# A change to a kernel

A Trainium2 kernel in raw Bass for eight cores. Each change is traced through the code before it is run; then its result is given, and at the end why.

## The inputs

From the reference program:

~~~python
kernel_name = 'mk_seq_postln_d1_jaxref_2048_0b6d9c'
~~~

The reference program's inputs, by name, type and shape, before any split over the cores:

~~~text
L0_attn_x: float32 [4, 2048, 2048]
L0_attn_w_q: float32 [2048, 2048]
L0_attn_w_k: float32 [2048, 2048]
L0_attn_w_v: float32 [2048, 2048]
L0_attn_w_o: float32 [2048, 2048]
L0_attn_gate: float32 [1]
L0_attn_memories: float32 [4, 2048, 2048]
L0_attn_memory_norms: float32 [4, 2048]
L0_ffn_w_up: float32 [4096, 2048]
L0_ffn_w_down: float32 [2048, 4096]
~~~

## The kernel

This version passes the check below. Parts that the changes do not touch are left out, as marked.

~~~python
import math
import numpy as np
import ml_dtypes
from contextlib import ExitStack
import concourse.bass as bass
import concourse.mybir as mybir
from concourse.bass_utils import run_bass_kernel_spmd
F32 = mybir.dt.float32
BF16 = mybir.dt.bfloat16
F8 = mybir.dt.float8e4
ALU = mybir.AluOpType
AX = mybir.AxisListType
AF = mybir.ActivationFunctionType
BF = ml_dtypes.bfloat16
D = 2048
S = 2048
M4 = 4
DI = 4096
NCK = 16
NCI = 32
OWN = 1024
CH = 512
ATT_SCALE = float(128) ** -0.5
LN_EPS = 1e-5
MAGIC = 12582912.0
ATT_EPS = 1e-6
Q_EPS = 1e-5
NB8 = 8
QUNITS = ([(oc, 0) for oc in range(4)] + [(oc, 1) for oc in range(4)]
          + [(oc, lc) for oc in range(4, NCK) for lc in (0, 1)]
          + [(oc, lc) for oc in range(NCK) for lc in (2, 3)])
NQ = len(QUNITS)
NPAIR = 8
NSTEP = 16 * NPAIR
MAG_Q, MAG_KV = 48, 14
SUM_STEP, THR_STEP, PIECE_STEP, LAST_PAIR = 45, 47, 50, 112
FIRST_MEM = {123: [0], 124: [1], 125: [2], 126: [3], 127: [4], 128: [5], 129: [6, 7]}
def beside(step):
    p, t = divmod(step, 16)
    if step >= NSTEP or (t >= 8 and p == NPAIR - 1):
        return [("m", 0, ss) for ss in FIRST_MEM.get(step, [])]
    return [("v", p, t), ("v", p, 8 + t)] if t < 8 else [("k", p + 1, t - 8)]
def cell_order():
    cells = [("k", 0, n) for n in range(8)]
    for step in range(NSTEP + 2):
        cells += beside(step)
        if step % 2 and step >= 3:
            cells.append(("o", (step - 3) // 2, 0))
        if step in (SUM_STEP, THR_STEP):
            cells.append(("w", step, 0))
    return {c: i for i, c in enumerate(cells)}
CELL = cell_order()
NA, NP = 30, 64
def build_program():
    nc = bass.Bass("TRN2", target_bir_lowering=False)
    dt = nc.dram_tensor
    xB = dt("xB", [4 * 128, NCK * CH], F32, kind="ExternalInput")
    x_own = dt("x_own", [OWN, D], F32, kind="ExternalInput")
    wqB = dt("wqB", [NCK * 128, NCK * 128], F32, kind="ExternalInput")
    wkB = dt("wkB", [8 * 128, NCK * 256], F32, kind="ExternalInput")
    wvB = dt("wvB", [8 * 128, NCK * 256], F32, kind="ExternalInput")
    woB = dt("woB", [4 * 128, NCK * CH], F32, kind="ExternalInput")
    memB = dt("memB", [16 * 128, NCK * CH], F32, kind="ExternalInput")
    mnB = dt("mnB", [128, NCK * M4], F32, kind="ExternalInput")
    wupB = dt("wupB", [8 * 128, NCK * CH], F32, kind="ExternalInput")
    wdnB = dt("wdnB", [4 * 128, NCI * CH], F32, kind="ExternalInput")
    gate = dt("gate", [1, 1], F32, kind="ExternalInput")
    maskc = dt("maskc", [128, 256], BF16, kind="ExternalInput")
    identb = dt("identb", [128, 128], BF16, kind="ExternalInput")
    ident4 = dt("ident4", [4, 4], F32, kind="ExternalInput")
    onesrf = dt("onesrf", [1, 128], F32, kind="ExternalInput")
    onescf = dt("onescf", [128, 1], F32, kind="ExternalInput")
    out = dt("out", [OWN, D], F32, kind="ExternalOutput")
    wup8 = dt("wup8", [8 * 128, NCK * CH], F8, kind="Internal")
    wdn8 = dt("wdn8", [4 * 128, NCI * CH], F8, kind="Internal")
    x2d = dt("x2d", [OWN, D], F32, kind="Internal")
    sigd = dt("sigd", [NCK * 128, OWN], BF16, kind="Internal")
    root = ExitStack()
    with root:
        def sem(name):
            return root.enter_context(nc.semaphore(name))
        base = (int(nc.sbuf_base) + 31) // 32 * 32
        def tile(name, parts, cols, dtype, at):
            return nc.alloc_sbuf_tensor_at(name, [parts, cols], dtype, offset=base + at)
        idb = tile("idb", 128, 128, BF16, 212544)
        onerf = tile("onerf", 1, 128, F32, 212000)
        onecf = tile("onecf", 128, 1, F32, 211968)
        gb = tile("gb", 128, 2, F32, 211680)
        wtilb = tile("wtilb", 128, M4, F32, 211648)
        coefb = tile("coefb", 128, 8 * M4, F32, 211520)
        rr = tile("rr", 1, 16, F32, 211456)
        swpart = tile("swpart", 128, 128, F32, 210816)
        swr = tile("swr", 1, 8, F32, 210464)
        mntf = tile("mntf", 128, NCK * M4, F32, 210176)
        mntb = tile("mntb", 128, NCK * M4, BF16, 210048)
        xTb = tile("xTb", 128, NCK * S, BF16, 0)
        wq = [tile("wq%d" % i, 128, NCK * 128, BF16, (131072 if i < 8 else 32768) + 4096 * i) for i in range(NCK)]
        qT = tile("qT", 128, NCK * OWN, BF16, 98304)
        lsT = tile("lsT", 128, NCK * OWN, BF16, 98304)
        qneg = [tile("qneg0", 128, CH, F32, 176128), tile("qneg1", 128, CH, F32, 178176)]
        qexp = [tile("qexp0", 128, CH, F32, 180224), tile("qexp1", 128, CH, F32, 182272)]
        sig = [tile("sig%d" % i, 128, CH, BF16, 184320 + 1024 * i) for i in range(3)]
        maskb = tile("maskb", 128, 256, BF16, 187392)
        nmax = tile("nmax", 128, 4, F32, 187904)
        den = tile("den", 128, 4, F32, 187936)
        rden = tile("rden", 128, 4, F32, 187968)
        sbar = tile("sbar", 128, NQ, F32, 188000)
        sbarF = tile("sbarF", 128, NCK, F32, 188256)
        id4 = tile("id4", 4, 4, F32, 188320)
        swst = [tile("swst%d" % i, 128, 1024, F32, 188416 + 4096 * i) for i in range(4)]
        rawT = tile("rawT", 4, OWN, F32, 204800)
        kw = tile("kw", 128, NCK * 256, BF16, 131072)
        vw = tile("vw", 128, NCK * 256, BF16, 139264)
        kT = [tile("kT0", 128, 2 * S, BF16, 147456), tile("kT1", 128, 2 * S, BF16, 65536)]
        vv = [tile("vv0", 128, 16 * 256, BF16, 155648), tile("vv1", 128, 16 * 256, BF16, 73728)]
        pt = [tile("pt0", 128, 16 * 256, BF16, 81920), tile("pt1", 128, 16 * 256, BF16, 90112)]
        pp = [tile("pp%d" % i, 128, S, BF16, 163840 + 4096 * i) for i in range(3)]
        sigT = tile("sigT", 128, NCK * OWN, BF16, 131072)
        ring = (0, 16384, 32768, 188416)
        memt = [tile("mem%d" % i, 128, NCK * CH, BF16, at) for i, at in enumerate(ring)]
        acc = [tile("acc0", 128, 8 * CH, F32, 49152), tile("acc1", 128, 8 * CH, F32, 81920)]
        mtok = tile("mtok", 128, 8 * CH, BF16, 65536)
        wstA = [tile("wstA0", 128, 2048, F32, 188416), tile("wstA1", 128, 2048, F32, 196608)]
        wstM = [tile("wstM0", 128, 2048, F32, 163840), tile("wstM1", 128, 2048, F32, 73728)]
        tnb = tile("tnb", 128, 2048, BF16, 176128)
        tout = [tile("tout0", 128, 2048, F8, 180224), tile("tout1", 128, 2048, F8, 182272)]
        wos = [tile("wos%d" % i, 128, NCK * CH, BF16, 16384 * i) for i in range(4)]
        yb = [tile("yb0", 128, D, F32, 180224), tile("yb1", 128, D, F32, 188416)]
        mag = tile("mag", 128, D, F32, 196608)
        xq = tile("xq", 128, D, BF16, 204800)
        xqT = tile("xqT", 128, 8 * D, BF16, 65536)
        wup = [tile("wup%d" % j, 128, NCK * CH, F8, 131072 + 8192 * j if j < 6 else 98304 + 8192 * (j - 6))
               for j in range(8)]
        wdn = [tile("wdn%d" % u, 128, NCI * CH, F8, at) for u, at in enumerate((65536, 81920, 114688, 98304))]
        rA, rB, rC = (tile("r%d" % i, 128, DI, BF16, at) for i, at in enumerate((57344, 180224, 188416)))
        rbuf = [rA, rB, rC, rB, rC, rB, rC, rB]
        sq = [tile("sq0", 128, 1024, F32, 196608), tile("sq1", 128, 1024, F32, 200704)]
        rq = [tile("rq0", 128, 1024, BF16, 204800), tile("rq1", 128, 1024, BF16, 206848)]
        rqT = [tile("rqT%d" % ss, 128, DI, BF16, 8192 * ss) for ss in range(8)]
        yd = [tile("yd%d" % i, 128, D, F32, 131072 + 8192 * i) for i in range(4)]
        magc = tile("magc", 128, 1, F32, 208896)
        sw4 = tile("sw4", 128, 4, F32, 208928)
        swupb, swdnb, thrup, thrdn = (sw4[:, i:i + 1] for i in range(4))
        st1 = tile("st1", 128, 48, F32, 209056)
        mv1 = tile("mv1", 128, 16, F32, 209248)
        mv2 = tile("mv2", 128, 16, F32, 209312)
        pm = tile("pm", 128, 16, F32, 209376)
        c8 = [tile("c8_%d" % i, 128, 8, F32, 209440 + 32 * i) for i in range(17)]
        (ve1, sd1, rs1, nb1, mx1, qs1, f1, rm2, hm2, ih2, s2c, hh2, f2, ve2, sd2, rs2, nb2) = c8
        ps_all = root.enter_context(nc.psum_tensor("ps_all", [128, 4096], F32))
        ps = [ps_all[:, i * 512:(i + 1) * 512] for i in range(8)]
        psb_all = ps_all.bitcast(BF16)
        psb = [psb_all[:, i * 1024:(i + 1) * 1024] for i in range(8)]
        v_own, s_own = sem("v_own"), sem("s_own")
        owned = {"v": 0, "s": 0}
        def vset(ins):
            owned["v"] += 1
            ins.then_inc(v_own, 1)
            nc.vector.wait_ge(v_own, owned["v"])
        def sset(ins):
            owned["s"] += 1
            ins.then_inc(s_own, 1)
            nc.scalar.wait_ge(s_own, owned["s"])
# ... lines 164 to 169 left out
        mem_in = [sem("mem_in%d" % i) for i in range(4)]
        q_mm, q_cp, q_ev, q_relu, q_exp, raw_mm, raw_v = (
            sem(n) for n in ("q_mm", "q_cp", "q_ev", "q_relu", "q_exp", "raw_mm", "raw_v"))
        sig_st = [sem("sig_st%d" % i) for i in range(3)]
        s_mm, mx_v, p_s, n_v, tb_mm, pt_ev = (
            sem(n) for n in ("s_mm", "mx_v", "p_s", "n_v", "tb_mm", "pt_ev"))
# ... lines 176 to 197 left out
        WO, UP, DN = 0, 32, 96
        def bank_of(c):
            return 2 + c % 6
        def piece(i):
            if i < 32:
                j, c = divmod(i, 4)
                return wup8, wupB, j, c * 2048
            u, c = divmod(i - 32, 8)
            return wdn8, wdnB, u, c * 2048
        def pieces_m(i):
            return NA + max(0, min(NP - NA, (NP - NA) * (i - 4) // 96))
        def mem_slot(k):
            return k % 4 if k else 3
        def mem_full(k):
            return 16 * 4 * len([i for i in range(k + 1) if mem_slot(i) == mem_slot(k)])
        areas, last_in, before = [], {0: -1, 1: -1}, []
        for step in range(NSTEP):
            j = step % 8
            area = (0, 1) if j >= 4 else (step % 2,)
            areas.append(area)
            before.append(max(last_in[a] for a in area))
            for a in area:
                last_in[a] = step
        def scores(step):
            n = 128 * (step % 8 + 1)
            if len(areas[step]) == 2:
                return ps_all[:, 0:2048].rearrange("p (w c) -> p w c", w=2)[:, :, 0:n]
            a = areas[step][0] * 1024
            return ps_all[:, a:a + 1024].rearrange("p (w c) -> p w c", w=2)[:, :, 0:n]
        pieces_of, piece_end = [], []
        for step in range(NSTEP):
            blocks = 2 * (step % 8 + 1)
            first = piece_end[-1] if piece_end else 0
            todo = [(s0, min(s0 + 8, blocks)) for s0 in range(0, blocks, 8)]
            pieces_of.append([(first + i, s0, s1) for i, (s0, s1) in enumerate(todo)])
            piece_end.append(first + len(todo))
        def pool_program(g):
            def chunk(lc):
                for dq in range(4):
                    g.dma_start(xTb[:, lc * 8192 + dq * 2048: lc * 8192 + (dq + 1) * 2048],
                                xB.ap()[lc * 128:(lc + 1) * 128, dq * 2048:(dq + 1) * 2048]
                                ).then_inc(x_in[lc] if lc else x0_in[dq], 16)
            def query_weights(oc):
                g.dma_start(wq[oc][:], wqB.ap()[oc * 128:(oc + 1) * 128, :]).then_inc(wq_in[oc], 16)
            query_weights(0)
            chunk(0)
            for oc in range(1, 4):
                query_weights(oc)
            g.dma_start(mntb[:], mnB.ap()).then_inc(mn_in, 16)
            chunk(1)
            for oc in range(4, NCK):
                query_weights(oc)
            chunk(2)
            chunk(3)
            for p in range(NPAIR):
                if p:
                    g.wait_ge(ac_mm, CELL["k", p - 1, 7] + 1)
                else:
                    g.wait_ge(q_mm, 32 + 4)
                g.dma_start(kw[:], wkB.ap()[p * 128:(p + 1) * 128, :]).then_inc(k_in, 16)
                if p:
                    g.wait_ge(ac_mm, CELL["v", p - 1, 15] + 1)
                else:
                    g.wait_ge(q_mm, 32 + 8)
                g.dma_start(vw[:], wvB.ap()[p * 128:(p + 1) * 128, :]).then_inc(v_in, 16)
            def memory(k):
                for dq in range(4):
                    g.dma_start(memt[mem_slot(k)][:, dq * 2048:(dq + 1) * 2048],
                                memB.ap()[k * 128:(k + 1) * 128, dq * 2048:(dq + 1) * 2048]
                                ).then_inc(mem_in[mem_slot(k)], 16)
            def sigma(dcs):
                for dc in dcs:
                    g.dma_start(sigT[:, dc * OWN:(dc + 1) * OWN], sigd.ap()[dc * 128:(dc + 1) * 128, :]
                                ).then_inc(sig_in, 16)
            g.wait_ge(th_v, NA)
            memory(0)
            for i in range(3):
                g.wait_ge(sig_st[i], 16 * len(range(i, 32, 3)))
            g.wait_ge(ac_mm, CELL["k", 7, 7] + 1)
            sigma(range(0, 4))
            g.wait_ge(s_mm, LAST_PAIR)
            sigma(range(8, 12))
            g.wait_ge(ac_mm, CELL["o", 55, 0] + 1)
            sigma(range(12, 16))
            g.wait_ge(ac_mm, CELL["v", 7, 15] + 1)
            sigma(range(4, 8))
            for k in range(1, 16):
                if k == 3:
                    g.wait_ge(ac_mm, CELL["m", 0, 7] + 1)
                elif k >= 5:
                    g.wait_ge(m_mm, 8 * (k - 4))
                memory(k)
            for ht in range(4):
                g.wait_ge(m_mm, (8 * 12, 8 * 13, 8 * 14, 8 * 14)[ht])
                if ht == 3:
                    g.wait_ge(m_ev, 24)
                for dq in range(4):
                    g.dma_start(wos[ht][:, dq * 2048:(dq + 1) * 2048],
                                woB.ap()[ht * 128:(ht + 1) * 128, dq * 2048:(dq + 1) * 2048]
                                ).then_inc(wo_in[ht], 16)
            g.wait_ge(th_v, NP)
            g.wait_ge(wt_st[0], 16 * (NP // 2))
            g.wait_ge(wt_st[1], 16 * (NP // 2))
            for b in range(2):
                if b:
                    g.wait_ge(m_mm, 120)
                g.dma_start(yb[b][:], x_own.ap()[b * 128:(b + 1) * 128, :]).then_inc(xr_in[b], 16)
            for j in range(6):
                g.dma_start(wup[j][:], wup8.ap()[j * 128:(j + 1) * 128, :]).then_inc(wu_in[j], 16)
            def keep(b):
                g.wait_ge(x2_s, b + 1)
                g.dma_start(x2d.ap()[b * 128:(b + 1) * 128, :], yb[b % 2][:]).then_inc(x2_st[b % 2], 16)
            for b in range(6):
                keep(b)
                g.wait_ge(x2_st[b % 2], 16 * (b // 2 + 1))
                g.wait_ge(mag_s, b + 1)
                g.dma_start(yb[b % 2][:], x_own.ap()[(b + 2) * 128:(b + 3) * 128, :]).then_inc(xr_in[b % 2], 16)
            keep(6)
            g.wait_ge(cell_mm, UP)
            for j in (6, 7):
                g.dma_start(wup[j][:], wup8.ap()[j * 128:(j + 1) * 128, :]).then_inc(wu_in[j], 16)
            keep(7)
            g.wait_ge(cell_mm, UP + 32)
            g.dma_start(wdn[0][:], wdn8.ap()[0:128, :]).then_inc(wd_in[0], 16)
            g.dma_start(wdn[2][:], wdn8.ap()[256:384, :]).then_inc(wd_in[2], 16)
            g.wait_ge(cell_mm, UP + 48)
            g.dma_start(wdn[1][:, 0:8192], wdn8.ap()[128:256, 0:8192]).then_inc(wd_in[1], 16)
            g.wait_ge(cell_mm, DN)
            g.dma_start(wdn[1][:, 8192:16384], wdn8.ap()[128:256, 8192:16384]).then_inc(wd_in[1], 16)
            g.wait_ge(x2_st[0], 64)
            g.wait_ge(x2_st[1], 64)
            g.dma_start(yd[0][:], x2d.ap()[0:128, :]).then_inc(x2_in[0], 16)
            g.dma_start(wdn[3][:], wdn8.ap()[384:512, :]).then_inc(wd_in[3], 16)
            for ss in range(1, 8):
                if ss >= 4:
                    g.wait_ge(out_st[ss % 4], 16)
                g.dma_start(yd[ss % 4][:], x2d.ap()[ss * 128:(ss + 1) * 128, :]).then_inc(x2_in[ss % 4], 16)
        def sync_program(sy):
            for dst, given in ((idb, identb), (onerf, onesrf), (onecf, onescf), (id4, ident4),
                               (maskb, maskc), (mntf, mnB)):
                sy.dma_start(dst[:], given.ap()).then_inc(const_in, 16)
            sy.dma_start(gb[0:1, 0:1], gate.ap()).then_inc(const_in, 16)
            for n in range(32):
                oc, lc = QUNITS[n]
                sy.wait_ge(q_ev, n + 1)
                sy.dma_start(sigd.ap()[oc * 128:(oc + 1) * 128, lc * CH:(lc + 1) * CH], sig[n % 3][:]
                             ).then_inc(sig_st[n % 3], 16)
            for i in range(128):
                buf = i % 4
                if i >= 4:
                    sy.wait_ge(sw_red, i - 3)
                if i < 64:
                    rb, chb = divmod(i, 8)
                    part = wupB.ap()[rb * 128:(rb + 1) * 128, chb * 1024:(chb + 1) * 1024]
                else:
                    rb, chb = divmod(i - 64, 16)
                    part = wdnB.ap()[rb * 128:(rb + 1) * 128, chb * 1024:(chb + 1) * 1024]
                sy.dma_start(swst[buf][:], part).then_inc(sw_in[buf], 16)
            sy.wait_ge(sw_red, 128)
            def fetch(i):
                kept, given, row, col = piece(i)
                wst = wstA if i < NA else wstM
                sy.dma_start(wst[i % 2][:], given.ap()[row * 128:(row + 1) * 128, col:col + 2048]
                             ).then_inc(wt_in[i % 2], 16)
            fetch(0)
            fetch(1)
            for i in range(NP):
                kept, given, row, col = piece(i)
                if i + 2 == NA:
                    sy.wait_ge(n_v, NSTEP)
                    sy.wait_ge(ac_mm, len(CELL))
                sy.wait_ge(th_v, i + 1)
                sy.dma_start(kept.ap()[row * 128:(row + 1) * 128, col:col + 2048], tout[i % 2][:]
                             ).then_inc(wt_st[i % 2], 16)
                if i + 2 < NP:
                    fetch(i + 2)
            for ss in range(8):
                sy.wait_ge(ob_s, ss + 1)
                sy.dma_start(out.ap()[ss * 128:(ss + 1) * 128, :], yd[ss % 4][:]).then_inc(out_st[ss % 4], 16)
            for i in range(4):
                sy.wait_ge(out_st[i], 32)
        def tensor_program(t):
            def raw(n):
                oc, lc = QUNITS[n]
                t.wait_ge(mn_in, 16)
                t.wait_ge(q_ev, n + 1)
                t.matmul(ps[6 + lc][0:M4, 0:CH], mntb[:, oc * M4:(oc + 1) * M4], sig[n % 3][:],
                         start=(oc == 0), stop=(oc == NCK - 1)).then_inc(raw_mm, 1)
            for n, (oc, lc) in enumerate(QUNITS):
                t.wait_ge(wq_in[oc], 16)
                if n >= 4:
                    t.wait_ge(q_ev, n - 3)
                if lc:
                    t.wait_ge(x_in[lc], 64)
                for dc in range(NCK):
                    if n == 0 and dc % 4 == 0:
                        t.wait_ge(x0_in[dc // 4], 16)
                    mm = t.matmul(ps[n % 4][:, 0:CH], wq[oc][:, dc * 128:(dc + 1) * 128],
                                  xTb[:, lc * 8192 + dc * CH: lc * 8192 + (dc + 1) * CH],
                                  start=(dc == 0), stop=(dc == NCK - 1))
                mm.then_inc(q_mm, 1)
                if 2 <= n < 34:
                    raw(n - 2)
            def free_cell(cell):
                i = CELL[cell]
                if i >= 2:
                    t.wait_ge(ac_ev, i - 1)
                return ps[4 + i % 2]
            def keys(p, n):
                hip, st = divmod(n, 4)
                t.wait_ge(k_in, 16 * (p + 1))
                dst = free_cell(("k", p, n))
                for dc in range(NCK):
                    mm = t.matmul(dst[:, 0:CH], kw[:, dc * 256 + hip * 128: dc * 256 + hip * 128 + 128],
                                  xTb[:, st * 8192 + dc * CH: st * 8192 + (dc + 1) * CH],
                                  start=(dc == 0), stop=(dc == NCK - 1))
                mm.then_inc(ac_mm, 1)
            def values(p, kb):
                t.wait_ge(v_in, 16 * (p + 1))
                dst = free_cell(("v", p, kb))
                c0 = (kb // 4) * 8192 + (kb % 4) * 128
                for dc in range(NCK):
                    mm = t.matmul(dst[:, 0:256], xTb[:, c0 + dc * CH: c0 + dc * CH + 128],
                                  vw[:, dc * 256:(dc + 1) * 256], start=(dc == 0), stop=(dc == NCK - 1))
                mm.then_inc(ac_mm, 1)
            for n in range(8):
                keys(0, n)
                if n == 1:
                    t.wait_ge(q_ev, NQ)
                    t.wait_ge(g_sig, 1)
                    t.matmul(ps[2][:, 0:1], onerf[:, :], rr[0:1, 15:16], start=True, stop=True).then_inc(g_mm, 1)
                    t.wait_ge(sg_all, 1)
                    for oc in range(NCK):
                        mm = t.matmul(ps[0][0:1, 0:M4], sbarF[:, oc:oc + 1], mntf[:, oc * M4:(oc + 1) * M4],
                                      start=(oc == 0), stop=(oc == NCK - 1))
                    mm.then_inc(rel_mm, 1)
                if n == 4:
                    t.wait_ge(wt_v, 1)
                    t.matmul(ps[1][:, 0:M4], onerf[:, :], rr[0:1, 9:13], start=True, stop=True).then_inc(wt_mm, 1)
                    t.wait_ge(raw_v, 2)
                    for ss in range(8):
                        mm = t.matmul(ps[3][:, ss * M4:(ss + 1) * M4], rawT[0:M4, ss * 128:(ss + 1) * 128],
                                      id4[0:M4, 0:M4], start=True, stop=True)
                    mm.then_inc(rawt_mm, 1)
            t.wait_ge(coef_v, 8)
            t.wait_ge(g_v, 1)
            def retrieve(k, ss, dst):
                for dc in range(NCK):
                    mm = t.matmul(dst[:, 0:CH], sigT[:, dc * OWN + ss * 128: dc * OWN + (ss + 1) * 128],
                                  memt[mem_slot(k)][:, dc * CH:(dc + 1) * CH],
                                  start=(dc == 0), stop=(dc == NCK - 1))
                return mm
            def scored(step):
                p, h, j = step // 16, step // 8, step % 8
                n = 128 * (j + 1)
                if step % 16 == 0:
                    t.wait_ge(ac_ev, CELL["k", p, 7] + 1)
                if before[step] >= 0:
                    t.wait_ge(p_s, before[step] + 1)
                dst = scores(step)
                k0 = (h % 2) * S
                qq = qT[:, h * OWN + j * 128: h * OWN + (j + 1) * 128]
                for w in range(2):
                    for c0 in range(0, n, CH):
                        c1 = min(n, c0 + CH)
                        t.matmul(dst[:, w, c0:c1], qq, kT[p % 2][:, k0 + w * OWN + c0: k0 + w * OWN + c1],
                                 start=True, stop=(c1 < n))
                for w in range(2):
                    mm = t.matmul(dst[:, w, n - 128:n], idb[:], maskb[:, w * 128:(w + 1) * 128],
                                  start=False, stop=True)
                mm.then_inc(s_mm, 1)
            def weights_turned(step):
                n = 128 * (step % 8 + 1)
                t.wait_ge(n_v, step + 1)
                for b, s0, s1 in pieces_of[step]:
                    if b >= 2:
                        t.wait_ge(pt_ev, b - 1)
                    for s_ in range(s0, s1):
                        c0 = (s_ % 2) * n + (s_ // 2) * 128
                        mm = t.transpose(psb[6 + b % 2][:, (s_ - s0) * 128:(s_ - s0 + 1) * 128],
                                         pp[step % 3][:, c0:c0 + 128], idb[:])
                    mm.then_inc(tb_mm, 1)
            def outputs(i):
# ... lines 481 to 487 left out
                for s_ in range(blocks):
                    kb = (s_ % 2) * 8 + s_ // 2
                    c0 = 0 if s_ < blocks - 2 else 128
                    mm = t.matmul(dst[:, c0:256], vv[p % 2][:, kb * 256 + (h % 2) * 128: kb * 256 + (h % 2) * 128 + 128],
                                  pt[i % 2][:, s_ * 256 + c0:(s_ + 1) * 256],
                                  start=(s_ == 0), stop=(s_ == blocks - 1))
                mm.then_inc(ac_mm, 1)
            for step in range(NSTEP + 2):
                if step < NSTEP:
                    scored(step)
                for kind, p_, n in beside(step):
                    if kind == "k":
                        keys(p_, n)
                    elif kind == "v":
                        values(p_, n)
                    else:
                        t.wait_ge(sig_in, 256)
                        t.wait_ge(mem_in[mem_slot(0)], mem_full(0))
# ... lines 506 to 521 left out
            def turned(oc):
                t.wait_ge(m_ev, 32 * (oc // 4 + 1) - 8)
                if oc >= 2:
                    t.wait_ge(t_ev, oc - 1)
                for ss in range(8):
                    c0 = ss * CH + (oc % 4) * 128
                    mm = t.transpose(psb[6 + oc % 2][:, ss * 128:(ss + 1) * 128], mtok[:, c0:c0 + 128], idb[:])
                mm.then_inc(t_mm, 1)
# ... lines 530 to 538 left out
            def cell_bank(c):
                if c >= 6:
                    t.wait_ge(cell_ev, c - 5)
                return ps[bank_of(c)]
            def projected(ss, ht, dcs):
                for dc in dcs:
                    mm = t.matmul(ps[bank_of(WO + 4 * ss + ht)],
                                  lsT[:, dc * OWN + ss * 128: dc * OWN + (ss + 1) * 128],
                                  wos[ht][:, dc * CH:(dc + 1) * CH],
                                  start=(dc == 0), stop=(dc == NCK - 1))
                return mm
            def x_turned(ss):
                t.wait_ge(xq_v, ss + 1)
                for h2 in range(2):
                    i = 2 * ss + h2
                    if i >= 2:
                        t.wait_ge(tr_ev, i - 1)
                    for j in range(8):
                        dc = h2 * 8 + j
                        mm = t.transpose(psb[i % 2][:, j * 128:(j + 1) * 128],
                                         xq[:, dc * 128:(dc + 1) * 128], idb[:])
                    mm.then_inc(tr_mm, 1)
# ... lines 561 to 582 left out
            def r_turned(ss, k):
                n = 4 * ss + k
                t.wait_ge(rq_v, n + 1)
                t.wait_ge(tr_ev, 16 + n - 1)
                for j in range(8):
                    mm = t.transpose(psb[n % 2][:, j * 128:(j + 1) * 128],
                                     rq[n % 2][:, j * 128:(j + 1) * 128], idb[:])
                mm.then_inc(tr_mm, 1)
# ... lines 591 to 606 left out
            for ss in range(8):
                t.wait_ge(tr_ev, 16 + 4 * (ss + 1))
                for u in range(4):
                    c = DN + 4 * ss + u
                    dst = cell_bank(c)
                    if ss == 0:
                        t.wait_ge(wd_in[u], 32 if u == 1 else 16)
                    for ic in range(NCI):
                        mm = t.matmul(dst, rqT[ss][:, ic * 128:(ic + 1) * 128],
# ... lines 616 to 621 left out
        def scalar_program(s):
            s.wait_ge(const_in, 112)
            s.activation(rr[0:1, 15:16], gb[0:1, 0:1], AF.Sigmoid).then_inc(g_sig, 1)
            for n in range(NQ):
                s.wait_ge(q_mm, n + 1)
                if n >= 2:
                    s.wait_ge(q_ev, n - 1)
                s.activation(qneg[n % 2][:], ps[n % 4][:, 0:CH], AF.Relu, scale=-1.0).then_inc(q_relu, 1)
                s.wait_ge(q_relu, n + 1)
                s.activation(qexp[n % 2][:], qneg[n % 2][:], AF.Exp, scale=-1.0).then_inc(q_exp, 1)
            def taken(cell):
# ... lines 633 to 637 left out
                    dst, given = kT[p % 2][:, hip * S + st * CH: hip * S + (st + 1) * CH], bank[:, 0:CH]
                elif kind == "m":
                    s.wait_ge(ac_mm, i + 1)
                    s.activation(acc[0][:, n * CH:(n + 1) * CH], bank[:, 0:CH], AF.Copy,
                                 scale=coefb[:, n * M4:n * M4 + 1]).then_inc(ac_ev, 1)
                    return
                elif kind == "v":
                    dst, given = vv[p % 2][:, n * 256:(n + 1) * 256], bank[:, 0:256]
                elif kind == "o":
                    h, two = divmod(p, 4)
                    dst, given = lsT[:, h * OWN + two * 256: h * OWN + (two + 1) * 256], bank[:, 0:256]
                if kind == "w":
                    dst, given = (swr[0:1, 0:2], bank[0:1, 0:2]) if p == SUM_STEP else (sw4[:, 0:4], bank[:, 0:4])
                s.wait_ge(ac_mm, i + 1)
                s.activation(dst, given, AF.Copy).then_inc(ac_ev, 1)
            def weights_taken(step):
                i, half = divmod(step, 2)
                for b, s0, s1 in pieces_of[step]:
                    s.wait_ge(tb_mm, b + 1)
                    if i >= 2:
                        s.wait_ge(ac_mm, CELL["o", i - 2, 0] + 1)
                    dst = pt[i % 2][:, s0 * 256:s1 * 256].rearrange("p (c w) -> p c w", w=256)
                    s.activation(dst[:, :, half * 128:(half + 1) * 128],
                                 psb[6 + b % 2][:, 0:(s1 - s0) * 128].rearrange("p (c w) -> p c w", w=128), AF.Copy
                                 ).then_inc(pt_ev, 1)
            def rel_weights():
                s.wait_ge(rel_v, 1)
                s.activation(rr[0:1, 9:13], rr[0:1, 5:9], AF.Exp).then_inc(rel_exp, 1)
            for n in range(8):
                taken(("k", 0, n))
                if n == 1:
                    rel_weights()
            s.wait_ge(coef_v, 8)
            for step in range(NSTEP + 3):
                cells = beside(step)
                if 2 <= step <= NSTEP + 1:
                    weights_taken(step - 2)
                if step % 2 == 0 and step >= 4:
                    taken(("o", (step - 4) // 2, 0))
                if step - 1 in (SUM_STEP, THR_STEP):
                    taken(("w", step - 1, 0))
                if len(cells) == 2 and step < NSTEP:
                    taken(cells.pop(0))
                if step < NSTEP:
                    n = 128 * (step % 8 + 1)
                    s.wait_ge(mx_v, step + 1)
                    if step >= 3:
                        s.wait_ge(tb_mm, piece_end[step - 3])
                    s.activation(pp[step % 3][:, 0:2 * n].rearrange("p (w c) -> p w c", w=2), scores(step), AF.Exp,
                                 bias=nmax[:, step % 4:step % 4 + 1], accum_out=den[:, step % 4:step % 4 + 1]
                                 ).then_inc(p_s, 1)
                for cell in cells:
                    taken(cell)
            def x_taken(ss):
                for h2 in range(2):
                    i = 2 * ss + h2
                    s.wait_ge(tr_mm, i + 1)
                    s.activation(xqT[:, ss * D + h2 * 1024: ss * D + (h2 + 1) * 1024],
                                 psb[i % 2][:, 0:1024], AF.Copy).then_inc(tr_ev, 1)
            s.wait_ge(th_v, NP)
            for b in range(8):
                y = yb[b % 2][:]
                s.wait_ge(l1a_v, b + 1)
                s.activation(sd1[:, b:b + 1], ve1[:, b:b + 1], AF.Sqrt).then_inc(l1_s, 1)
                s.wait_ge(l1b_v, b + 1)
                s.activation(y, y, AF.Identity, bias=nb1[:, b:b + 1], scale=rs1[:, b:b + 1]).then_inc(x2_s, 1)
                if b:
                    x_taken(b - 1)
                s.wait_ge(l1c_v, b + 1)
                if b:
                    s.wait_ge(xq_v, b)
                s.activation(mag[:], y, AF.Identity, bias=magc[:, 0:1], scale=qs1[:, b:b + 1]).then_inc(mag_s, 1)
            x_taken(7)
            def r_taken(ss, k):
                n = 4 * ss + k
                s.wait_ge(tr_mm, 16 + n + 1)
                s.activation(rqT[ss][:, k * 1024:(k + 1) * 1024], psb[n % 2][:, 0:1024], AF.Copy
                             ).then_inc(tr_ev, 1)
            for ss in range(8):
                s.wait_ge(s2_v, ss + 1)
                for k in range(4):
                    n = 4 * ss + k
                    if n >= 2:
                        s.wait_ge(rq_v, n - 1)
                    s.activation(sq[n % 2][:], rbuf[ss][:, k * 1024:(k + 1) * 1024], AF.Square,
                                 scale=s2c[:, ss:ss + 1]).then_inc(sq_s, 1)
                    if k >= 2:
                        r_taken(ss, k - 2)
                r_taken(ss, 2)
                r_taken(ss, 3)
            for b in range(8):
                y = yd[b % 4][:]
                s.wait_ge(l2a_v, b + 1)
                s.activation(sd2[:, b:b + 1], ve2[:, b:b + 1], AF.Sqrt).then_inc(l2_s, 1)
                s.wait_ge(l2b_v, b + 1)
                s.activation(y, y, AF.Identity, bias=nb2[:, b:b + 1], scale=rs2[:, b:b + 1]).then_inc(ob_s, 1)
        def vector_program(v):
            def magnitude(i):
                buf = i % 4
                v.wait_ge(sw_in[buf], 16 * (i // 4 + 1))
                v.reduce_sum(swpart[:, i:i + 1], swst[buf][:], AX.X, apply_absolute_value=True
                             ).then_inc(sw_red, 1)
            mags = 0
            for n, (oc, lc) in enumerate(QUNITS):
                if lc < 2:
                    v.wait_ge(q_relu, n + 1)
                    v.tensor_single_scalar(qT[:, oc * OWN + lc * CH: oc * OWN + (lc + 1) * CH],
                                           ps[n % 4][:, 0:CH], ATT_SCALE, ALU.mult).then_inc(q_cp, 1)
                v.wait_ge(q_exp, n + 1)
                if n >= 3:
                    v.wait_ge(q_ev, n - 2)
                    v.wait_ge(raw_mm, min(32, n - 2))
                    v.wait_ge(sig_st[n % 3], 16 * len(range(n % 3, min(n, 32), 3)))
                v.scalar_tensor_tensor(sig[n % 3][:], ps[n % 4][:, 0:CH], 0.0, qexp[n % 2][:], ALU.max, ALU.add,
                                       accum_out=sbar[:, oc * 4 + lc: oc * 4 + lc + 1]).then_inc(q_ev, 1)
                if n == 34:
                    v.wait_ge(raw_mm, 32)
                    for lc_ in range(2):
                        v.tensor_copy(rawT[0:M4, lc_ * CH:(lc_ + 1) * CH], ps[6 + lc_][0:M4, 0:CH]
                                      ).then_inc(raw_v, 1)
                for _ in range(1 + n % 2 if n >= NQ - 32 else 0):
                    magnitude(mags)
                    mags += 1
            v.wait_ge(q_ev, NQ)
            vset(v.tensor_reduce(sbarF[:], sbar[:].rearrange("p (c l) -> p c l", l=4), AX.X, ALU.add))
            v.nop().then_inc(sg_all, 1)
            v.wait_ge(g_mm, 1)
            vset(v.tensor_copy(gb[:, 0:1], ps[2][:, 0:1]))
            v.tensor_scalar(gb[:, 1:2], gb[:, 0:1], -1.0, 1.0, ALU.mult, ALU.add).then_inc(g_v, 1)
            v.wait_ge(rel_mm, 1)
            vset(v.tensor_single_scalar(rr[0:1, 0:M4], ps[0][0:1, 0:M4], 1.0 / S, ALU.mult))
            vset(v.reduce_max(rr[0:1, 4:5], rr[0:1, 0:M4], AX.X))
            v.tensor_single_scalar(rr[0:1, 5:9], rr[0:1, 0:M4], rr[0:1, 4:5], ALU.subtract).then_inc(rel_v, 1)
            v.wait_ge(rel_exp, 1)
            vset(v.reduce_sum(rr[0:1, 13:14], rr[0:1, 9:13], AX.X))
            vset(v.reciprocal(rr[0:1, 14:15], rr[0:1, 13:14]))
            v.tensor_single_scalar(rr[0:1, 9:13], rr[0:1, 9:13], rr[0:1, 14:15], ALU.mult).then_inc(wt_v, 1)
            v.wait_ge(wt_mm, 1)
            vset(v.tensor_copy(wtilb[:], ps[1][:, 0:M4]))
            v.wait_ge(rawt_mm, 1)
            vset(v.tensor_single_scalar(coefb[:], ps[3][:, 0:8 * M4], ATT_EPS, ALU.max))
            vset(v.reciprocal(coefb[:], coefb[:]))
            for ss in range(8):
                v.tensor_mul(coefb[:, ss * M4:(ss + 1) * M4], coefb[:, ss * M4:(ss + 1) * M4], wtilb[:]
                             ).then_inc(coef_v, 1)
            for _ in range(MAG_KV):
                magnitude(mags)
                mags += 1
            v.wait_ge(g_v, 1)
            def divided(step):
                c = step % 4
                n = 128 * (step % 8 + 1)
                v.wait_ge(p_s, step + 1)
                vset(v.reciprocal(rden[:, c:c + 1], den[:, c:c + 1]))
                v.tensor_scalar(pp[step % 3][:, 0:2 * n], pp[step % 3][:, 0:2 * n], rden[:, c:c + 1], gb[:, 1:2],
                                ALU.mult, ALU.mult).then_inc(n_v, 1)
            def mean_parts():
                v.wait_ge(sw_red, 128)
                vset(v.reduce_sum(pm[:, 0:1], swpart[:, 0:64], AX.X))
                v.reduce_sum(pm[:, 1:2], swpart[:, 64:128], AX.X).then_inc(swred_v, 1)
            def thresholds():
                v.wait_ge(ac_ev, CELL["w", SUM_STEP, 0] + 1)
                vset(v.tensor_scalar(swr[0:1, 2:4], swr[0:1, 0:2], 1.0 / (D * DI), Q_EPS, ALU.mult, ALU.max))
                v.tensor_single_scalar(swr[0:1, 4:6], swr[0:1, 2:4], 0.5, ALU.mult).then_inc(swsc_v, 1)
            def ternary_half(n):
                i, second = divmod(n, 2)
                thr = thrup if i < 32 else thrdn
                wst = (wstA if i < NA else wstM)[i % 2]
                if not second:
                    v.wait_ge(wt_in[i % 2], 16 * (i // 2 + 1))
                    if i:
                        v.wait_ge(th_v, i)
                    vset(v.tensor_scalar(tnb[:], wst[:], -1.0, thr, ALU.mult, ALU.is_gt))
                else:
                    if i >= 2:
                        v.wait_ge(wt_st[i % 2], 16 * (i // 2))
                    v.scalar_tensor_tensor(tout[i % 2][:], wst[:], thr, tnb[:],
                                           ALU.is_gt, ALU.subtract, saturate=False).then_inc(th_v, 1)
            halves = 0
            for step in range(NSTEP):
                c = step % 4
                v.wait_ge(s_mm, step + 1)
                v.tensor_reduce(nmax[:, c:c + 1], scores(step), AX.XY, ALU.max, negate=True).then_inc(mx_v, 1)
                if step:
                    divided(step - 1)
                for _ in range(min(2 if step % 8 < 4 else 1, 128 - mags)):
                    magnitude(mags)
                    mags += 1
                if step == SUM_STEP - 1:
                    mean_parts()
                if step == SUM_STEP + 1:
                    thresholds()
                if step == PIECE_STEP - 1:
                    v.wait_ge(ac_ev, CELL["w", THR_STEP, 0] + 1)
                if step >= PIECE_STEP and halves < 2 * NA:
                    ternary_half(halves)
                    halves += 1
            divided(NSTEP - 1)
            v.memset(magc[:], MAGIC)
            def gated(oc):
                cols = slice(oc * OWN, (oc + 1) * OWN)
                v.wait_ge(t_mm, oc + 1)
                v.scalar_tensor_tensor(lsT[:, cols], psb[6 + oc % 2][:, 0:1024], gb[:, 0:1], lsT[:, cols],
                                       ALU.mult, ALU.add).then_inc(t_ev, 1)
            v.wait_ge(ac_ev, len(CELL))
            for i in range(120):
                k, ss = divmod(i + 8, 8)
                et, m = divmod(k, 4)
                coef = coefb[:, ss * M4 + m:ss * M4 + m + 1]
                sums = acc[min(et, 1)][:, ss * CH:(ss + 1) * CH]
                v.wait_ge(m_mm, i + 1)
                if m and i >= 8:
                    v.wait_ge(m_ev, i - 7)
                if m == 0:
                    v.tensor_scalar(sums, ps[i % 6][:, 0:CH], coef, None, ALU.mult).then_inc(m_ev, 1)
                elif m < 3:
                    v.scalar_tensor_tensor(sums, ps[i % 6][:, 0:CH], coef, sums, ALU.mult, ALU.add).then_inc(m_ev, 1)
                else:
                    if et:
                        v.wait_ge(t_mm, 4 * et)
                    v.scalar_tensor_tensor(mtok[:, ss * CH:(ss + 1) * CH], ps[i % 6][:, 0:CH], coef, sums,
                                           ALU.mult, ALU.add).then_inc(m_ev, 1)
                if k >= 4 and m == 0 and ss >= 2 and ss % 2 == 0:
                    gated(k - 4 + ss // 2 - 1)
                if k >= 4 and m == 1 and ss == 0:
                    gated(k - 5 + 3)
                for piece_ in range(pieces_m(i), pieces_m(i + 1)):
                    ternary_half(2 * piece_)
                    ternary_half(2 * piece_ + 1)
            for oc in range(12, 16):
                gated(oc)
            def wo_cell(ss, ht):
                c = WO + 4 * ss + ht
                y = yb[ss % 2][:, ht * CH:(ht + 1) * CH]
                if ht == 0:
                    v.wait_ge(xr_in[ss % 2], 16 * (ss // 2 + 1))
                v.wait_ge(cell_mm, c + 1)
                v.tensor_tensor(y, ps[bank_of(c)], y, ALU.add).then_inc(cell_ev, 1)
                v.wait_ge(cell_ev, c + 1)
                s0 = (ss % 2) * 24 + ht * 6
                vset(v.bn_stats(st1[:, s0:s0 + 6], y))
            def ln1_moments(b):
                vset(v.bn_aggr(mv1[:, 2 * b:2 * b + 2], st1[:, (b % 2) * 24:(b % 2) * 24 + 24]))
                v.tensor_single_scalar(ve1[:, b:b + 1], mv1[:, 2 * b + 1:2 * b + 2], LN_EPS, ALU.add
                                       ).then_inc(l1a_v, 1)
            def ln1_scale(b):
                v.wait_ge(l1_s, b + 1)
                vset(v.reciprocal(rs1[:, b:b + 1], sd1[:, b:b + 1]))
                v.tensor_scalar(nb1[:, b:b + 1], mv1[:, 2 * b:2 * b + 1], -1.0, rs1[:, b:b + 1],
                                ALU.mult, ALU.mult).then_inc(l1b_v, 1)
            def x_scale(b):
                v.wait_ge(x2_s, b + 1)
                vset(v.reduce_max(mx1[:, b:b + 1], yb[b % 2][:], AX.X, apply_absolute_value=True))
                vset(v.tensor_single_scalar(mx1[:, b:b + 1], mx1[:, b:b + 1], Q_EPS, ALU.max))
                vset(v.reciprocal(qs1[:, b:b + 1], mx1[:, b:b + 1]))
                v.tensor_single_scalar(qs1[:, b:b + 1], qs1[:, b:b + 1], 127.0, ALU.mult).then_inc(l1c_v, 1)
                vset(v.tensor_scalar(f1[:, b:b + 1], mx1[:, b:b + 1], 1.0 / 127.0, swupb,
                                     ALU.mult, ALU.mult))
            def x_whole(b):
                v.wait_ge(mag_s, b + 1)
                if b:
                    v.wait_ge(tr_mm, 2 * b)
                v.tensor_single_scalar(xq[:], mag[:], MAGIC, ALU.subtract).then_inc(xq_v, 1)
            def ln1_step(b, ht):
                if ht == 0:
                    ln1_scale(b)
                elif ht == 1:
                    x_scale(b)
                elif ht == 3:
                    x_whole(b)
# ... lines 908 to 913 left out
            def up_cell(ss, j):
                c = UP + 8 * ss + j
                if j == 0 and ss >= 1:
                    v.wait_ge(sq_s, 4 * ss - 4)
                    v.wait_ge(x2_st[0], 64)
                    v.wait_ge(x2_st[1], 64)
                v.wait_ge(cell_mm, c + 1)
                v.tensor_scalar(rbuf[ss][:, j * CH:(j + 1) * CH], ps[bank_of(c)], 0.0, None, ALU.max, ALU.max,
                                accum_out=pm[:, (ss % 2) * 8 + j:(ss % 2) * 8 + j + 1]).then_inc(cell_ev, 1)
            def r_scale(ss):
                one = slice(ss, ss + 1)
                v.wait_ge(cell_ev, UP + 8 * ss + 8)
                vset(v.reduce_max(rm2[:, one], pm[:, (ss % 2) * 8:(ss % 2) * 8 + 8], AX.X))
                vset(v.tensor_scalar(hm2[:, one], rm2[:, one], f1[:, one], math.sqrt(Q_EPS), ALU.mult, ALU.max))
                vset(v.reciprocal(ih2[:, one], hm2[:, one]))
                v.tensor_scalar(s2c[:, one], ih2[:, one], f1[:, one], math.sqrt(127.0), ALU.mult, ALU.mult
                                ).then_inc(s2_v, 1)
                vset(v.tensor_scalar(hh2[:, one], hm2[:, one], hm2[:, one], 1.0 / 127.0, ALU.mult, ALU.mult))
                vset(v.tensor_scalar(f2[:, one], hh2[:, one], swdnb, None, ALU.mult))
            def r_whole(ss, k):
                n = 4 * ss + k
                v.wait_ge(sq_s, n + 1)
                v.wait_ge(tr_mm, 16 + max(0, n - 1))
                v.tensor_scalar(rq[n % 2][:], sq[n % 2][:], MAGIC, MAGIC, ALU.add, ALU.subtract).then_inc(rq_v, 1)
# ... lines 938 to 945 left out
            def down_cell(ss, u):
                c = DN + 4 * ss + u
                y = yd[ss % 4][:, u * CH:(u + 1) * CH]
                if u == 0:
                    v.wait_ge(x2_in[ss % 4], 16 * (ss // 4 + 1))
                v.wait_ge(cell_mm, c + 1)
                v.scalar_tensor_tensor(y, ps[bank_of(c)], f2[:, ss:ss + 1], y, ALU.mult, ALU.add
                                       ).then_inc(cell_ev, 1)
                v.wait_ge(cell_ev, c + 1)
                s0 = (ss % 2) * 24 + u * 6
                vset(v.bn_stats(st1[:, s0:s0 + 6], y))
# ... lines 957 to 978 left out
def own_rows(h):
    return np.concatenate([np.arange(b * 128, (b + 1) * 128) for b in range(h, 16, 2)])
def _mask(h):
    p = np.arange(128)
    tri = np.where(p[None, :] <= p[:, None], 0.0, -1e9)
    other = np.full((128, 128), -1e9 if h == 0 else 0.0)
    return np.concatenate([tri, other], axis=1).astype(BF)
_CONSTS = None
def _consts():
    global _CONSTS
    if _CONSTS is None:
        _CONSTS = {
            "identb": np.eye(128, dtype=BF),
            "ident4": np.eye(4, dtype=np.float32),
            "onesrf": np.ones((1, 128), np.float32),
            "onescf": np.ones((128, 1), np.float32),
        }
    return _CONSTS
def _blocked(w, width):
    rows, cols = w.shape
    b = w.reshape(rows // 128, 128, cols // width, width).transpose(2, 1, 0, 3)
    return np.ascontiguousarray(b.reshape(cols // width * 128, rows // 128 * width))
# ... lines 1001 to 1033 left out
~~~

## The check

Each version is built for the chip and then run in the instruction-level simulator with its race detector on. The run must end, and the outputs must be finite and agree with the reference within bounds. A version can fail by a data race, a semaphore race, a deadlock, NaN or inf, wrong values, a read of memory that it has not written, or a refusal by the build. The simulator fills memory that was never written with NaN and refuses most reads of bytes that still belong to an earlier tile. The race detector takes semaphore waits and drains, with what follows from them, as order. Queue order serves between TensorE's matmuls and transposes, except in the row-tile case below; on another engine it does not order a compute instruction's write after an earlier compute instruction's read, whatever the distance. It also counts as data races, when nothing orders them, two engines on one PSUM bank and 32-partition quadrant, reads included; two matmuls from different row tiles of one tiling mode into one bank and quadrant; and two Pool instructions in which different Q7 cores both read or both write the same 16 partitions, the cores being counted from each operand's start partition. A wait on an engine's compute instruction covers its earlier compute instructions. Most reads of SBUF or PSUM bytes last written under another tensor's name are refused, padding included.

## Change 1, to the kernel above

~~~diff
--- before.py
+++ after.py
@@ -32,7 +32,7 @@
 NQ = len(QUNITS)
 NPAIR = 8
 NSTEP = 16 * NPAIR
-MAG_Q, MAG_KV = 48, 14
+MAG_Q, MAG_KV = 57, 5
 SUM_STEP, THR_STEP, PIECE_STEP, LAST_PAIR = 45, 47, 50, 112
 FIRST_MEM = {123: [0], 124: [1], 125: [2], 126: [3], 127: [4], 128: [5], 129: [6, 7]}
 def beside(step):
@@ -755,7 +755,7 @@
                     for lc_ in range(2):
                         v.tensor_copy(rawT[0:M4, lc_ * CH:(lc_ + 1) * CH], ps[6 + lc_][0:M4, 0:CH]
                                       ).then_inc(raw_v, 1)
-                for _ in range(1 + n % 2 if n >= NQ - 32 else 0):
+                for _ in range(1 + n % 2 if n >= NQ - 38 else 0):
                     magnitude(mags)
                     mags += 1
             v.wait_ge(q_ev, NQ)
~~~

### Trace

1. Hunk 1 sets `MAG_Q, MAG_KV` from 48, 14 to 57, 5. `MAG_KV` is the trip count of the magnitude loop after `coef_v`; `MAG_Q` has no printed use. Hunk 2 moves the start of the in-loop `magnitude(mags)` calls from `n >= NQ - 32` to `n >= NQ - 38`. The places touched are `swst[0..3]`, `swpart` columns, `sw_in[0..3]` and `sw_red`, plus where the vector queue waits.

2. Counts first. `QUNITS` has 4 + 4 + 12·2 + 16·2 = 64 entries, so `NQ` = 64. The old range is n = 32..63: 16 even trips with one call and 16 odd trips with two, giving 48. The new range is n = 26..63: 19 even and 19 odd, giving 19 + 38 = 57. After the second loop `mags` is 48 + 14 = 62 before and 57 + 5 = 62 after. The step loop, `min(2 if step % 8 < 4 else 1, 128 - mags)`, therefore starts from the same number, and each of the 128 columns is still summed once. The constants agree.

3. Does the index order of `swpart` or the buffer turn change? `buf = i % 4` and `16 * (i // 4 + 1)` depend only on i, and i still runs 0, 1, 2 and on. Sync refills a buffer after `sy.wait_ge(sw_red, i - 3)`, so buffer 0 for i = 4 waits for one reduction. That closes the reuse question.

4. Who fills `swst[0]` before the first call, now at n = 26? `magnitude(0)` issues `v.wait_ge(sw_in[buf], 16 * (i // 4 + 1))`, that is `sw_in[0]` >= 16. The printed increment is in `sync_program`: `sy.dma_start(swst[buf][:], part).then_inc(sw_in[buf], 16)`. The pool and other printed programs issue no such DMA.

5. Where does that DMA stand on the sync queue? After the constants comes `for n in range(32):` with `sy.wait_ge(q_ev, n + 1)` and the store of `sig[n % 3]`. Only after all 32 trips does `for i in range(128):` begin. The last of those waits is `q_ev` >= 32. The first four `swst` loads have no wait of their own, yet the sequencer meets them in program order, behind that wait.

6. What is `q_ev` when the vector queue reaches the new call? `q_ev` is raised by `v.scalar_tensor_tensor(sig[n % 3][:], ...).then_inc(q_ev, 1)`, once per unit, on the vector queue. In trip n = 26 this raises it to 27, and `magnitude(0)` follows in the same trip (26 is even, one call). The trips n = 27..31, which would raise `q_ev` to 28..32, lie behind the wait in `magnitude(0)`.

7. Both sides by hand. Vector: n = 0..25 pass as before, n = 26 raises `q_ev` to 27, then waits for `sw_in[0]` >= 16. Sync: store trips n = 0..26 pass, since trip 26 needs `q_ev` >= 27; trip n = 27 waits for `q_ev` >= 28. Vector needs a DMA that sync issues after `q_ev` >= 32; sync needs increments that vector issues after that DMA. The cycle has no other exit: no printed line elsewhere raises `q_ev` or `sw_in`.

8. Was the old start safe against the same cycle? At n = 32 the vector queue has already raised `q_ev` to 33, so all 32 sync waits can be met and the loads are issued. The old bound 32 is the store count, so any first call at n <= 30 closes the cycle; 26 is inside that range.

9. The other engines run dry: tensor stops at `t.wait_ge(q_ev, n - 3)` for n = 31 (needs 28), and scalar stops at its `q_ev` or `q_mm` waits. Nothing they do frees either queue.

10. The remaining places: the shortened `MAG_KV` loop and the earlier reductions touch the same bytes in the same order, so they raise no race. The left-out semaphore lines cannot alter the queue order printed here. The forecast is a certain hang on every schedule, at the vector wait on `sw_in[0]` in trip n = 26.

Verdict before the run: it deadlocks (chance of passing: 2 in 100).

### Result

The version deadlocked.

~~~text
DeadlockException: Deadlock detected!
simulate(): machine quiescent with 5 timeline(s) still parked — deadlock:
  Core 0: DVE waits for SP, SP waits for DVE.
  Core 0: DVE is stuck at I-16645 (EventSemaphore, just before kernel.py:738): sw_in0 (Sem131) is 0 and must be >= 16. SP I-514 (DMACopy, kernel.py:355) would add 16, but comes 10 instructions after I-504, where SP is stuck; 31 more instructions would add to it.
  Core 0: SP is stuck at I-504 (EventSemaphore, just before kernel.py:343): q_ev (Sem141) is 27 and must be >= 28. DVE I-16653 (TensorScalarPtr, kernel.py:751) would add 1, but comes 8 instructions after I-16645, where DVE is stuck; 36 more instructions would add to it.
  Core 0: ACT is stuck at I-14547 (EventSemaphore, just before kernel.py:629): q_ev (Sem141) is 27 and must be >= 28. DVE I-16653 (TensorScalarPtr, kernel.py:751) would add 1, but comes 8 instructions after I-16645, where DVE is stuck; 36 more instructions would add to it.
  Core 0: PE is stuck at I-1620 (EventSemaphore, just before kernel.py:384): q_ev (Sem141) is 27 and must be >= 28. DVE I-16653 (TensorScalarPtr, kernel.py:751) would add 1, but comes 8 instructions after I-16645, where DVE is stuck; 36 more instructions would add to it.
  Core 0: PL is stuck at I-217 (EventSemaphore, just before kernel.py:257): q_mm (Sem139) is 30 and must be >= 36. PE I-1639 (Matmult, kernel.py:395) would add 1, but comes 19 instructions after I-1620, where PE is stuck; 33 more instructions would add to it.
~~~

## Trying a fix

Steps 5 to 7 found this fault: DVE holds at sw_in0 >= 16 while SP holds at q_ev 27 of 28. A repair must keep the first call at n = 32 and fit 57 calls into 32 trips; reordering the sync queue would touch more lines.

~~~diff
--- before.py
+++ after.py
@@ -756,5 +756,5 @@
                         v.tensor_copy(rawT[0:M4, lc_ * CH:(lc_ + 1) * CH], ps[6 + lc_][0:M4, 0:CH]
                                       ).then_inc(raw_v, 1)
-                for _ in range(1 + n % 2 if n >= NQ - 38 else 0):
+                for _ in range(1 + (n >= NQ - 25) if n >= NQ - 32 else 0):
                     magnitude(mags)
                     mags += 1
~~~

The first call follows the increment that takes q_ev to 33, so all 32 store waits of sync can be met. Trips 32 to 38 make one call each and trips 39 to 63 two, which is 7 + 50 = 57; with MAG_KV at 5, mags still reaches 62. Each refill still waits for its buffer's reduction. The risk is a miscount or an unprinted use of MAG_Q, and both look small. Chance of passing: 96 in 100.

The patched version passed the check.

The run confirms that the first call in trip 32 frees both queues; the patched version was not run on a chip. That the counts agree follows from the code: the step loop goes on until `mags` is 128, so a small miscount could pass as well. The patch cures the fault. It gives up the start at n = 26 and packs the nine added reductions into the later trips. "must keep the first call at n = 32" is false: trip 31 has already raised `q_ev` to 32, so n = 31 would do.

## Why change 1 failed

Each queue issues in order and stops at an unmet wait, so a wait must not depend on an increment placed behind it in its own queue, even by way of another queue. Before the change, all the increments that the sync stores needed came ahead of the first `magnitude(mags)`. A chip would likely hang too (not run); the Trainium skill's page "Debugging Trainium Hangs" lists unsatisfiable semaphore waits among the usual causes.

The trace in hindsight. The forecast was right. Steps 5 to 7 decided it, and step 8 gives the bound that the repair has to respect.

Step 9 is false where it says tensor stops at "`t.wait_ge(q_ev, n - 3)` for n = 31 (needs 28)". With `q_mm` at 30, trip n = 29 had finished its unit's matmuls; the stop is `t.wait_ge(q_ev, n + 1)` in `raw(27)`, called in that trip, which also needs 28. Trip 31 is never reached. The scalar stop, left vague there, is the `q_ev` wait of n = 29: n - 1 = 28.

Step 10 leans on left-out semaphore lines, but the result bears out that they do not break the cycle.

To carry over. When a consumer's wait is moved earlier in its queue, check that the producer's queue can reach the awaited DMA without increments that the consumer issues only after that wait.
